# A change to a kernel

A Trainium2 kernel in raw Bass. Each change is traced through the code before it is run; then its result is given, and at the end why.

## The inputs

From the reference program:

~~~python
kernel_name = 'mk_xattn_ffn_d1_seqx_r8_9e6e47'
~~~

The reference program's inputs, by name, type and shape:

~~~text
x: float32 [16, 128, 256]
fside_S2_0: float32 [128]
ctx_2048: float32 [16, 128, 256]
L0_xattn_k: float32 [16, 256]
L0_ffn_Wg: float32 [16, 256]
L0_ffn_W1: float32 [16, 176, 256]
L0_ffn_W3: float32 [16, 176, 256]
L0_ffn_W2: float32 [16, 256, 176]
L0_ffn_Ws1: float32 [352, 256]
L0_ffn_Ws3: float32 [352, 256]
L0_ffn_Ws2: float32 [256, 352]
~~~

## The kernel

This version passes the check below. Parts that the changes do not touch are left out, as marked.

~~~python
from contextlib import ExitStack
import numpy as np
import concourse.bass as bass
from concourse import mybir
ALU = mybir.AluOpType
ACT = mybir.ActivationFunctionType
AX_X = mybir.AxisListType.X
F32 = mybir.dt.float32
BF16 = mybir.dt.bfloat16
I32 = mybir.dt.int32
U32 = mybir.dt.uint32
P = 128
B, D, L = 16, 128, 256
H, C = 16, 8
HH = H // 2
UNITS = B * D // P
LB = L // P
KV = HH * P
EPS = 1e-5
E, TOPK, G = 16, 4, 4
GE = E // G
TOP_G = 2
INTER = 176
HI = INTER // 2
# ... lines 25 to 31 stand in the diff
GT = 4
GROUPS = UNITS // GT
TB = GT
BATCHES = UNITS // TB
ROUTE0 = 6
# ... lines 37 to 43 stand in the diff
ROUND = float(3 << 22)
def build(nc, x_d, ctx_d, ctxt_d, ctxr_d, toep_d, bias_d, wg_d, w13_d, w2_d, ws13_d, ws2_d, out_d):
    rows_d = nc.dram_tensor("rows_scratch", ((E + 1) * REGION, ROW), F32, kind="Internal").ap()
    y_d = nc.dram_tensor("y_scratch", (TOPK * TOK + 2 * E * P, L), F32, kind="Internal").ap()
    with ExitStack() as ctx:
        def sb(name, shape, dt=F32):
            return ctx.enter_context(nc.sbuf_tensor(name, shape, dt))
        def sem(name):
            return ctx.enter_context(nc.semaphore(name))
        heads_ps = [ctx.enter_context(nc.psum_tensor(f"heads{i}", [P, 1024], F32)) for i in range(2)]
        bank = [heads_ps[i // 2][:, i % 2 * 512:(i % 2 + 1) * 512] for i in range(4)]
        bank += [ctx.enter_context(nc.psum_tensor(f"bank{i}", [P, 512], F32)) for i in range(4, 8)]
        w13 = sb("w13", [P, E, LB, 2 * INTER])
        ws13 = sb("ws13", [P, LB, 2, SW])
        ws2 = sb("ws2", [P, len(CHUNKS), L])
        w2 = sb("w2", [HI, E, 2, L])
# ... lines 60 to 70 left out
        resid = sb("resid", [P, UNITS, L])
        rows = sb("rows", [P, UNITS, ROW])
        xn_tr_all = sb("xn_tr_all", [P, UNITS, LB, P])
# ... lines 74 to 78 left out
        ident = sb("ident", [P, P])
# ... lines 80 to 83 left out
        before = sb("before", [P, P], BF16)
        ones = sb("ones", [P, P], BF16)
        low = sb("low", [P, G, G])
        io_e = sb("io_e", [P, E])
# ... lines 88 to 93 stand in the diff
        top_i = sb("top_i", [P, TB, 8], U32)
        sel_bf = sb("sel_bf", [P, UNITS, E], BF16)
# ... lines 96 to 101 stand in the diff
        wide_rep = ctx_rep[:].rearrange("p q h l -> p (q h l)")
        NE = TB * E
        SMALL = 160
        tmp = sb("route_tmp", [P, 13 * NE + SMALL])
# ... lines 106 to 111 stand in the diff
            cut[0] += n
            return tf[:, cut[0] - n:cut[0]]
        xg = [carve(ROW) for _ in range(DEPTH)]
        x_tr = [carve(L).rearrange("p (b n) -> p b n", b=LB) for _ in range(2)]
        act1 = [carve(INTER) for _ in range(2)]
        hid = [carve(INTER) for _ in range(2)]
        hid_tr = [carve(2 * P)[0:HI, :].rearrange("p (b n) -> p b n", b=2) for _ in range(2)]
        y_sb = [carve(L) for _ in range(DEPTH)]
        picked = carve(2 * DEPTH).rearrange("p (b i) -> p b i", i=2)
        act_s = [kv_flat[:, 3 * GT * P:4 * GT * P], prod[:, 0, 0:2, :].rearrange("p h l -> p (h l)")]
        hid_s = [mem.rearrange("p (c n) -> p c n", c=len(CHUNKS))
# ... lines 123 to 137 stand in the diff
        up_ps = [bank[i][:, 0:2 * INTER] for i in (0, 1)]
        ht_ps = [bank[i][0:HI, 0:2 * P].rearrange("p (b n) -> p b n", b=2) for i in (2, 3)]
        dn_ps = [bank[i][:, 0:L] for i in (4, 5)]
        xt_ps = [bank[i][:, 0:L].rearrange("p (b n) -> p b n", b=LB) for i in (6, 7)]
        wait_taken = sem("wait_taken")
        toep_in = [sem(f"toep_in{n}") for n in range(4)]
        bias_in, wg_in, wsh_in, w_in = sem("bias_in"), sem("wg_in"), sem("wsh_in"), sem("w_in")
        x_in = [sem(f"x_in{n}") for n in range(5)]
        ctr_in, cn_in, cr_in = ([sem(f"{n}{q}") for q in range(2)] for n in ("ctx_tr_in", "ctx_n_in", "ctx_rep_in"))
        const = sem("const")
        skipw_ready, sums_ready = sem("skipw_ready"), sem("sums_ready")
        m1, q1, e1, p1, b1 = sem("mean1"), sem("square1"), sem("vareps1"), sem("rstd1"), sem("shift1")
# ... lines 150 to 153 left out
        m2, q2, e2, p2, b2 = sem("mean2"), sem("square2"), sem("vareps2"), sem("rstd2"), sem("shift2")
        row_ready, xt_done, xnt_all = sem("row_ready"), sem("xt_done"), sem("xnt_all")
        logits_done, logits_ready = sem("logits_done"), sem("logits_ready")
        r = sem("route_step")
        counted, pad_ready, owners_ready, map_done = sem("counted"), sem("pad_ready"), sem("owners_ready"), sem("map_done")
        mx_sub, exp_done, sel_ready, rank_done, slots_ready, map_ready, placed = (
            sem("mx_sub"), sem("exp_done"), sem("sel_ready"), sem("rank_done"), sem("slots_ready"), sem("map_ready"), sem("placed"))
        scattered, padded = sem("scattered"), sem("padded")
        s_up, s_silu, s_hid, s_down = sem("shared_up"), sem("shared_silu"), sem("shared_hid"), sem("shared_down")
        rows_in = [sem(f"rows_in{b}") for b in range(DEPTH)]
        xtr_ps, xtr_ready, up_done, silu_done, hid_ready, ht_done, htr_ready, dn_done = (
            sem("xtr_ps"), sem("xtr_ready"), sem("up_done"), sem("silu_done"), sem("hid_ready"), sem("ht_done"),
# ... lines 166 to 172 stand in the diff
        def v_forward(q):
            part = v[:, q, :]
            return bass.AP(part.tensor, part.offset + P - 1, [list(part.ap[0]), [P, LB], [-1, P]])
        def at_least(eng, s, n):
            if isinstance(n, int) and n <= 0:
                return
# ... lines 179 to 193 stand in the diff
                sp.dma_start(resid[:, lo:hi, :], x_d[lo:hi].rearrange("u p l -> p u l")).then_inc(landed, 16)
            def load_tr(u):
                if u >= 2:
                    sp.wait_ge(kv_ready, u - 1)
                sp.dma_start(ctx_tr[:, u % 2, :, :].rearrange("p b n -> p (b n)"), ctxt_d[u]).then_inc(ctr_in[u % 2], 16)
            def load_n(u):
                if u >= 2:
                    sp.wait_ge(skip_ready, u - 1)
                    sp.wait_ge(vc_ready, u - 1)
                sp.dma_start(ctx_n[:, u % 2, :], ctx_d[u]).then_inc(cn_in[u % 2], 16)
# ... lines 204 to 242 left out
            sp.dma_start(rows_d[E * REGION:E * REGION + P], pad_row[:, 1, :]).then_inc(padded, 16)
            for e in range(E):
                at = sp.value_load(pad_at[0:1, e:e + 1], min_val=0, max_val=E * REGION)
                sp.dma_start(rows_d[bass.ds(at, P)], pad_row[:, 0, :]).then_inc(padded, 16)
            sp.wait_ge(map_ready, 1)
            sp.wait_ge(padded, 16 * (E + 1))
            def gather(t, b, before):
                if not (isinstance(t, int) and t < DEPTH):
                    sp.wait_ge(xtr_ps, t - (DEPTH - 1))
                    sp.wait_ge(taken, t - (DEPTH - 1))
                at = sp.value_load(tile_row[0:1, bass.ds(t, 1)], min_val=0, max_val=E * REGION)
# ... lines 254 to 264 stand in the diff
                for b in range(DEPTH):
                    sp.wait_ge(y_sent[b], sends[b])
                sp.dma_start(into.rearrange("p k u l -> p u (k l)"), y_v[:, bass.ds(u0, units), :]).then_inc(signal, 16)
            def store(i, u0, units):
                sp.wait_ge(finished, i + 1)
                sp.dma_start(out_d[bass.ds(u0, units)].rearrange("u p l -> p u l"), resid[:, bass.ds(u0, units), :]
                             ).then_inc(out_sent, 16)
            def gathers(m, lo, hi):
                for j in range(lo, hi):
                    gather(m * 8 + j, j % DEPTH, m * 2 + j // DEPTH)
# ... lines 275 to 304 stand in the diff
        @block.scalar
        def _(act):
            def moments(x, ln, u, m, sq, e):
# ... lines 308 to 409 left out
            def routed_step(t, b, before):
                p = b % 2
                silu(t, p)
                if not (isinstance(t, int) and t == LIVE - 1):
# ... lines 414 to 420 stand in the diff
        def _(pool):
            n = [0]
            def done(ins):
                n[0] += 1
                ins.then_inc(const, 1)
                pool.wait_ge(const, n[0])
# ... lines 427 to 457 left out
            def scatter(u, choices):
# ... lines 459 to 461 left out
                for k in choices:
                    pool.indirect_dma_start(
                        rows_d, bass.IndirectOffsetOnAxis(ap=slot_i[:, u, k:k + 1].bitcast(U32), axis=0),
                        rows[:, u, :], None).then_inc(scattered, 16)
            def routing_constants():
# ... lines 467 to 469 left out
                done(nc.gpsimd.memset(low[:], 1.0))
                done(nc.gpsimd.affine_select(out=low[:], in_=low[:], compare_op=ALU.is_gt, fill=0.0, base=0,
                                             pattern=[[1, G], [-1, G]], channel_multiplier=0))
                exact = dict(allow_small_or_imprecise_dtypes=True)
# ... lines 474 to 479 stand in the diff
                done(nc.gpsimd.memset(pad_row[:, :, 0:L + E], 0.0))
                done(nc.gpsimd.iota(pad_row[:, :, L + E:], [[E * P, 2], [P, E]], base=TOPK * TOK, channel_multiplier=1,
                                    **exact))
# ... lines 483 to 503 left out
            for u in range(UNITS - ROUTE0 - TB, UNITS):
                if u >= PACED:
                    pool.wait_ge(scattered, 16 * TOPK * u)
                scatter(u, range(TOPK))
            def send(t, b):
                pool.wait_ge(y_ready, t + 1)
                pool.wait_ge(dest_ready, t + 1)
                part(pool)
                pool.indirect_dma_start(
                    y_d, bass.IndirectOffsetOnAxis(ap=dest_i[b][:, 0:1].bitcast(U32), axis=0),
                    y_sb[b], None).then_inc(y_sent[b], 16)
# ... lines 515 to 522 stand in the diff
                dve.wait_ge(ctr_in[u % 2], 16 * (u // 2 + 1))
                dve.wait_ge(vt_ps, u + 1)
                if u >= 2:
                    dve.wait_ge(conv_done, 2 * (u - 1))
                nc.vector.tensor_tensor(
# ... lines 528 to 530 left out
                    .to_broadcast([P, LB * 2 * HH, C, C]), ALU.mult).then_inc(kv_ready, 1)
            def kv_half(par):
# ... lines 533 to 535 left out
                for blk in range(LB):
                    for m in range(2):
                        last = nc.vector.tensor_tensor(
# ... lines 539 to 573 left out
            def then(ins):
                n[0] += 1
                ins.then_inc(r, 1)
                dve.wait_ge(r, n[0])
# ... lines 578 to 603 left out
            def groups(b):
# ... lines 605 to 608 left out
                own = gm.unsqueeze(3).to_broadcast([P, TB, G, G])
# ... lines 610 to 623 left out
            def choose(b):
                for t in range(TB):
                    last = nc.vector.max(top8[:, t, :], te(5)[:, t, :])
                then(last)
                for t in range(TB):
                    last = nc.vector.max_index(top_i[:, t, :], top8[:, t, :], te(5)[:, t, :])
# ... lines 630 to 639 left out
            def places(b):
# ... lines 641 to 646 left out
                nc.vector.scalar_tensor_tensor(out[:, :, L + E:], te(8), 1.0,
                                               io_tok[:, tiles_of(b)].unsqueeze(2).to_broadcast([P, TB, E]),
                                               ALU.mult, ALU.add).then_inc(placed, 1)
# ... lines 650 to 653 left out
            def slots(b):
                wv = wide.rearrange("p (t k e) -> p t k e", k=TOPK, e=E)
                then(nc.vector.tensor_tensor(wv, onehot, te(2).unsqueeze(2).to_broadcast([P, TB, TOPK, E]),
                                             ALU.mult))
                slot_f = small(144, TB * TOPK)
                then(nc.vector.tensor_reduce(slot_f, wide.rearrange("p (n e) -> p n e", e=E), AX_X, ALU.add))
# ... lines 660 to 670 stand in the diff
                dve.wait_ge(counted, 1)
                then(nc.vector.tensor_copy(cnt, count_ps.rearrange("p t e -> p e t")))
                for at in range(0, E, TB):
                    last = nc.vector.tensor_tensor_scan(upto[:, at:at + TB, :].rearrange("p e u -> p (e u)"), go_on[:],
# ... lines 675 to 677 left out
                nc.vector.tensor_tensor(pad_at[:], upto[0:1, :, UNITS - 1], io_reg[0:1, :], ALU.add).then_inc(pad_ready, 1)
            def tile_starts():
                then(nc.vector.tensor_scalar(full, upto, 1.0 / P, ROUND, ALU.mult, ALU.add))
                then(nc.vector.tensor_scalar(full, full, ROUND, float(P), ALU.subtract, ALU.mult))
                then(nc.vector.tensor_tensor(short, full, upto, ALU.is_lt))
# ... lines 683 to 717 stand in the diff
                then(nc.vector.tensor_scalar(after, after, float(DEPTH), None, ALU.add))
                then(nc.vector.tensor_scalar(left, after, 1.0 / DEPTH, ROUND, ALU.mult, ALU.add))
                then(nc.vector.tensor_scalar(left, left, ROUND, float(DEPTH), ALU.subtract, ALU.mult))
                then(nc.vector.tensor_tensor(after, left, after, ALU.is_gt))
                then(nc.vector.scalar_tensor_tensor(left, after, -1.0 * DEPTH, left, ALU.mult, ALU.add))
                then(nc.vector.tensor_scalar(tile_row[:, TILES:].rearrange("p (i b) -> p i b", b=DEPTH), left, 16.0 / DEPTH, None,
# ... lines 724 to 730 stand in the diff
                b, stage = (u - ROUTE0) // TB, (u - ROUTE0) % TB
                if b >= 0 and stage == 0:
                    if b >= 1:
# ... lines 734 to 769 left out
            def hidden_shared(s):
                g, c = divmod(s, len(CHUNKS))
                rows_c = CHUNKS[c][1]
                dve.wait_ge(s_silu, s + 1)
                if g >= 2:
                    dve.wait_ge(s_down, GT * (g - 1))
                nc.vector.tensor_tensor(hid_s[g % 2][0:rows_c, c, :], act_s[s % 2][0:rows_c, :],
                                        bank[2 * (s % 2) + 1][0:rows_c, :], ALU.mult).then_inc(s_hid, 1)
            def add_z(u):
                dve.wait_ge(s_down, u + 1)
                nc.vector.tensor_tensor(resid[:, u, :], dn_ps[u % 2], resid[:, u, :], ALU.add).then_inc(z_added, 1)
            def take(t, b, before):
                src = xg[b]
                dve.wait_ge(rows_in[b], before * 16 + 16)
# ... lines 784 to 792 stand in the diff
            add_x(UNITS - 1)
            hidden_shared(0)
            keep_groups(2)
# ... lines 796 to 824 left out
            add_z(5)
            tile_starts()
            hidden_shared(7)
# ... lines 828 to 838 stand in the diff
            hidden_shared(10)
            hidden_shared(11)
            add_z(10)
# ... lines 842 to 844 left out
            def routed_step(t, b, before):
# ... lines 846 to 852 left out
            def add_part(i, to, mem, step):
                if step == 0:
                    nc.vector.tensor_tensor(mem[:, 0], mem[:, 0], mem[:, 1], ALU.add).then_inc(added, 1)
                if step == 1:
                    nc.vector.tensor_tensor(mem[:, 2], mem[:, 2], mem[:, 3], ALU.add).then_inc(added, 1)
                if step == 2:
                    dve.wait_ge(added, i * 3 + 2)
                    nc.vector.tensor_tensor(mem[:, 0], mem[:, 0], mem[:, 2], ALU.add).then_inc(added, 1)
                if step == 3:
                    dve.wait_ge(added, i * 3 + 3)
                    nc.vector.tensor_tensor(to, to, mem[:, 0], ALU.add).then_inc(finished, 1)
            def add_pair(i, u0, step):
# ... lines 865 to 892 stand in the diff
                pe.wait_ge(v_ready, u + 1)
                if u >= 1:
                    pe.wait_ge(kv_ready, u)
                for blk in range(LB):
                    last = nc.tensor.transpose(tr_ps[:, blk, :], v[:, u % 2, blk * P:(blk + 1) * P], ident[:])
                last.then_inc(vt_ps, 1)
            def convolve(u, par):
# ... lines 900 to 912 left out
                for i in range(HH // 2):
# ... lines 914 to 916 left out
                    last = nc.tensor.matmul(y_ps[par][:, i, P:], kv[:, q, 1, h * P:(h + 1) * P],
                                            toep[:, q * HH + h, 0:P], start=False, stop=True)
                last.then_inc(conv_done, 1)
            def sums(u, par):
# ... lines 921 to 925 left out
                for c in range(4):
                    last = nc.tensor.matmul(bank[4][32 * c:32 * c + 32, 0:L], sum_i[:, par, :],
# ... lines 928 to 936 left out
            def transpose_xn(u):
# ... lines 938 to 941 left out
                for blk in range(LB):
                    last = nc.tensor.transpose(xn_ps[:, blk, :], rows[:, u, blk * P:(blk + 1) * P], ident[:])
                last.then_inc(xt_done, 1)
            def router(u):
# ... lines 946 to 948 left out
                for blk in range(LB):
                    last = nc.tensor.matmul(logit_ps, xn_tr_all[:, u, blk, :], wg[:, blk, :],
                                            start=blk == 0, stop=blk == LB - 1)
                last.then_inc(logits_done, 1)
            def ranks(b):
# ... lines 954 to 960 left out
                for t in range(hi - 1):
                    to = max(t + 1, lo)
                    last = nc.tensor.matmul(rank_ps[b][:, to - lo:, :], ones[:],
# ... lines 964 to 988 left out
            def up(t, p, b):
                pe.reg_load(expert_of[b], tile_e[0:1, bass.ds(t, 1)])
                e = pe.snap(expert_of[b], min_val=0, max_val=E - 1)
# ... lines 992 to 997 stand in the diff
                                            start=blk == 0, stop=blk == LB - 1)
                last.then_inc(up_done, 1)
            def turn_h(w, p):
# ... lines 1001 to 1003 left out
                for c in range(2):
                    last = nc.tensor.transpose(ht_ps[p][:, c, :], hid[p][:, c * HI:(c + 1) * HI], ident[:])
                last.then_inc(ht_done, 1)
# ... lines 1007 to 1012 stand in the diff
                    last = nc.tensor.transpose(xt_ps[p][:, blk, :], src[:, blk * P:(blk + 1) * P], ident[:])
                last.then_inc(xtr_ps, 1)
            def tile_lists():
# ... lines 1016 to 1023 stand in the diff
                c0, rows_c = CHUNKS[c]
                if s >= 2:
                    pe.wait_ge(s_hid, s - 1)
                pe.wait_ge(xnt_all, GT * (g + 1))
                for w in range(2):
                    for blk in range(LB):
                        last = nc.tensor.matmul(
# ... lines 1031 to 1033 left out
                last.then_inc(s_up, 1)
            def down_shared(u):
                g, i = divmod(u, GT)
                pe.wait_ge(s_hid, len(CHUNKS) * (g + 1))
                if u >= 2:
                    pe.wait_ge(z_added, u - 1)
                for c, (_, rows_c) in enumerate(CHUNKS):
                    last = nc.tensor.matmul(dn_ps[u % 2], hid_s[g % 2][0:rows_c, c, i * P:(i + 1) * P],
                                            ws2[0:rows_c, c, :], start=c == 0, stop=c == len(CHUNKS) - 1)
                last.then_inc(s_down, 1)
            def down(t, p, b):
                e = pe.snap(expert_of[b], min_val=0, max_val=E - 1)
# ... lines 1046 to 1051 stand in the diff
                                            start=c == 0, stop=c == 1)
                last.then_inc(dn_done, 1)
            sums(UNITS - 1, 0)
# ... lines 1055 to 1088 left out
            def routed_step(t, b, before):
# ... lines 1090 to 1095 left out
                else:
                    if isinstance(t, int) and t < 4:
                        pe.wait_ge(z_added, UNITS - 3 + t)
# ... lines 1099 to 1105 stand in the diff
def kernel(x, fside_S2_0, ctx_2048, L0_xattn_k, L0_ffn_Wg, L0_ffn_W1, L0_ffn_W3, L0_ffn_W2, L0_ffn_Ws1, L0_ffn_Ws3,
           L0_ffn_Ws2):
    import concourse.bacc as bacc
# ... lines 1109 to 1132 left out
    ins = [nc.dram_tensor(n, a.shape, mybir.dt.from_np(a.dtype), kind="ExternalInput").ap() for n, a in arrays.items()]
# ... lines 1134 to 1138 left out
~~~

## The check

Each version is built for the chip and then run in the instruction-level simulator with its race detector on. The run must end, and the outputs must be finite and agree with the reference within bounds. A version can fail by a data race, a semaphore race, a deadlock, NaN or inf, wrong values, a read of memory that it has not written, or a refusal by the build. The simulator fills memory that was never written with NaN and refuses most reads of bytes that still belong to an earlier tile.

## Change 1, to the kernel above

~~~diff
--- before.py
+++ after.py
@@ -25,7 +25,9 @@
 NSH = 2
 TOK = B * D
 REGION = TOK + P
-TILES = TOK * TOPK // P + E
+TILES = TOK * TOPK // P + E // 2
+MIXED0, MIXED = 16, E // 2
+HALF = P // 2
 ROW = L + 2 * E
 SW = NSH * INTER
 CHUNKS = tuple((c, min(P, SW - c)) for c in range(0, SW, P))
@@ -37,7 +39,7 @@
 WARM_UP = 22
 WARM_ON = 10
 DEPTH = 4
-LIVE = TILES - 1
+LIVE = TILES
 PAIRS = UNITS // 2 - 1
 SPANS = tuple((2 * i, 2) for i in range(PAIRS)) + ((UNITS - 2, 1), (UNITS - 1, 1))
 PACED = 8
@@ -88,6 +90,7 @@
         go_on = sb("go_on", [P, TB * E])
         io_tok = sb("io_tok", [P, UNITS])
         io_p = sb("io_p", [P, 1])
+        io_2e = sb("io_2e", [P, MIXED])
         io_reg = sb("io_reg", [P, E])
         pad_row = sb("pad_row", [P, 2, ROW])
         top8 = sb("top8", [P, TB, 8])
@@ -96,6 +99,8 @@
         slot_i = sb("slot_i", [P, UNITS, TOPK], I32)
         tile_e = sb("tile_e", [1, TILES], I32)
         tile_need = sb("tile_need", [1, 2 * DEPTH], I32)
+        other_e = sb("other_e", [1, MIXED], I32)
+        other_row = sb("other_row", [1, MIXED], I32)
         tile_row = sb("tile_row", [1, TILES + len(SPANS) * DEPTH], I32)
         pad_at = sb("pad_at", [1, E], I32)
         kv_flat = kv[:].rearrange("p q b n -> p (q b n)")
@@ -106,6 +111,7 @@
         UE = UNITS * E
         by_expert = [kv_flat[:, 2048 + i * UE:2048 + (i + 1) * UE].rearrange("p (e u) -> p e u", u=UNITS) for i in range(5)]
         by_unit = [kv_flat[:, 2048 + i * UE:2048 + (i + 1) * UE].rearrange("p (u e) -> p u e", e=E) for i in range(5, 8)]
+        by_unit += [wide_rep[:, i * UE:(i + 1) * UE].rearrange("p (u e) -> p u e", e=E) for i in range(8)]
         tf = toep[:].rearrange("p h l -> p (h l)")
         cut = [0]
         def carve(n):
@@ -123,15 +129,25 @@
                  for mem in (wide_rep[:, 2560:2560 + 3 * GT * P], kv_flat[:, 0:3 * GT * P])]
         dest_i = [sb(f"dest_i{i}", [P, 1], I32) for i in range(DEPTH)]
         back = prod[:].rearrange("p g h l -> p (g h l)").rearrange("p (u k l) -> p k u l", k=TOPK, u=2)
-        back_last = [wide_rep[:, i * TOPK * L:(i + 1) * TOPK * L].rearrange("p (u k l) -> p k u l", k=TOPK, u=1)
-                     for i in range(2)]
+        xn_flat = xn_tr_all[:].rearrange("p u b n -> p (u b n)")
+        PAIR = 2 * TOPK * L
+        back_last = [wide_rep[:, i * PAIR:(i + 1) * PAIR].rearrange("p (u k l) -> p k u l", k=TOPK, u=2) for i in range(2)]
+        back_last += [xn_flat[:, i * TOPK * L:(i + 1) * TOPK * L].rearrange("p (u k l) -> p k u l", k=TOPK, u=1)
+                      for i in range(2)]
+        W13, W2 = LB * 2 * INTER, 2 * L
+        other_mem = ([xn_flat[:, i * (W13 + W2):(i + 1) * (W13 + W2)] for i in range(3)]
+                     + [ws13[:].rearrange("p b w n -> p (b w n)")[:, 0:W13 + W2]]
+                     + [kv_flat[:, i * (W13 + W2):(i + 1) * (W13 + W2)] for i in range(3)]
+                     + [rows[:].rearrange("p u r -> p (u r)")[:, 0:W13 + W2]])
+        other_w13 = [mem[:, 0:W13].rearrange("p (b n) -> p b n", b=LB) for mem in other_mem]
+        other_w2 = [mem[0:HI, W13:W13 + W2].rearrange("p (c n) -> p c n", c=2) for mem in other_mem]
         y_ps = [mem[:, :].rearrange("p (h l) -> p h l", l=L) for mem in heads_ps]
         o_ps = bank[4][:, 0:L]
         g_ps = bank[5][:, 0:L]
         tr_ps = bank[6][:, 0:L].rearrange("p (b n) -> p b n", b=LB)
         xn_ps = bank[7][:, 0:L].rearrange("p (b n) -> p b n", b=LB)
         logit_ps = bank[7][:, 256:256 + E]
-        map_ps = [bank[7][0:1, at:at + TILES] for at in (0, TILES, 2 * TILES)]
+        map_ps = [bank[7][0:1, at:at + TILES] for at in range(0, 5 * TILES, TILES)]
         rank_ps = [bank[i][:, at:at + NE].rearrange("p (t e) -> p t e", e=E) for i, at in
                    ((5, 256), (5, 256), (6, 0), (6, NE))]
         count_ps = bank[6][:, 256:256 + UNITS * E].rearrange("p (t e) -> p t e", e=E)
@@ -166,7 +182,9 @@
             sem("htr_ready"), sem("dn_done"))
         taken, dest_ready, z_added, y_ready = sem("taken"), sem("dest_ready"), sem("z_added"), sem("y_ready")
         y_sent = [sem(f"y_sent{b}") for b in range(DEPTH)]
-        back_in, last_in = sem("back_in"), [sem(f"last_in{i}") for i in range(2)]
+        back_in, last_in = sem("back_in"), [sem(f"last_in{i}") for i in range(4)]
+        other_in = [sem(f"other_in{g}") for g in range(MIXED)]
+        others_in = [sem(f"others_in{b}") for b in range(DEPTH)]
         added, finished = sem("added"), sem("finished")
         out_sent = sem("out_sent")
         block = ctx.enter_context(nc.Block())
@@ -179,15 +197,19 @@
             eng.wait_ge(s, n)
         def part(eng):
             eng.sem_inc(wait_taken, 1)
-        def routed(eng, step):
+        def routed(eng, step, until):
             for t in range(2 * DEPTH):
                 step(t, t % DEPTH, t // DEPTH)
-            with eng.Fori(2, LIVE // DEPTH) as it:
+            for t in range(2 * DEPTH, until):
+                step(t, t % DEPTH, t // DEPTH)
+            with eng.Fori(until // DEPTH, LIVE // DEPTH - 1) as it:
                 for b in range(DEPTH):
                     step(it * DEPTH + b, b, it)
-            for t in range(LIVE // DEPTH * DEPTH, LIVE):
+            for t in range(LIVE - DEPTH, LIVE):
                 step(t, t % DEPTH, t // DEPTH)
-        C_IDENT, C_SUM, C_BLOCKS, C_ALL = 4, 5, 8, 20
+        def is_mixed(t):
+            return isinstance(t, int) and MIXED0 <= t < MIXED0 + MIXED
+        C_IDENT, C_SUM, C_BLOCKS, C_ALL = 4, 5, 8, 21
         @block.sync
         def _(sp):
             def load_x(lo, hi, landed):
@@ -254,11 +276,26 @@
                 if isinstance(t, int) and t < 2 * DEPTH:
                     need = sp.value_load(tile_need[0:1, t:t + 1], min_val=16 * TOPK * PACED, max_val=16 * TOPK * UNITS)
                     sp.wait_ge(scattered, need)
-                sp.dma_start(xg[b], rows_d[bass.ds(at, P)]).then_inc(rows_in[b], 16)
+                if is_mixed(t):
+                    sp.dma_start(xg[b][0:HALF], rows_d[bass.ds(at, HALF)]).then_inc(rows_in[b], 16)
+                    also = sp.value_load(other_row[0:1, t - MIXED0:t - MIXED0 + 1], min_val=0, max_val=E * REGION + HALF)
+                    sp.dma_start(xg[b][HALF:P], rows_d[bass.ds(also, HALF)]).then_inc(others_in[b], 16)
+                else:
+                    sp.dma_start(xg[b], rows_d[bass.ds(at, P)]).then_inc(rows_in[b], 16)
+            def load_other(g):
+                if g < 4:
+                    sp.wait_ge(s_up, GROUPS * len(CHUNKS))
+                elif g < 7:
+                    sp.wait_ge(s_down, UNITS)
+                e = sp.value_load(other_e[0:1, g:g + 1], min_val=0, max_val=E - 1)
+                sp.dma_start(other_w13[g].rearrange("p b n -> p (b n)"),
+                             w13_d[:, bass.ds(e, 1), :, :].rearrange("p a b n -> p (a b n)")).then_inc(other_in[g], 16)
+                sp.dma_start(other_w2[g].rearrange("p c n -> p (c n)"),
+                             w2_d[:, bass.ds(e, 1), :, :].rearrange("p a b n -> p (a b n)")).then_inc(other_in[g], 16)
             y_v = y_d[0:TOPK * TOK].rearrange("(u p k) l -> p u (k l)", k=TOPK, p=P)
             def sends_of(i, b):
                 return sp.value_load(tile_row[0:1, bass.ds(i * DEPTH + (TILES + b), 1)],
-                                     min_val=16, max_val=16 * (TILES // DEPTH))
+                                     min_val=16, max_val=16 * (LIVE // DEPTH))
             def read_back(i, u0, units, into, signal, sends=None):
                 if sends is None:
                     sends = [sends_of(i, b) for b in range(DEPTH)]
@@ -275,30 +312,29 @@
             for t in range(2 * DEPTH):
                 gather(t, t % DEPTH, t // DEPTH)
             sp.wait_ge(scattered, 16 * TOPK * UNITS)
-            with sp.Fori(1, 3) as m:
-                gathers(m, 0, 8)
-            gathers(3, 0, 3)
+            for g in range(MIXED):
+                gathers(1, g, g + 1)
+                load_other(g)
+            gathers(2, 0, 8)
+            gathers(3, 0, 8)
+            for b in range(DEPTH):
+                gathers(4, b, b + 1)
             read_back(0, 0, 2, back, back_in)
-            gathers(3, 3, 8)
-            with sp.Fori(4, 9) as m:
+            gathers(4, 4, 8)
+            with sp.Fori(5, 9) as m:
                 sends = []
                 for b in range(DEPTH):
                     gathers(m, b, b + 1)
-                    sends.append(sends_of(m - 3, b))
-                store(m - 4, m * 2 - 8, 2)
-                read_back(m - 3, m * 2 - 6, 2, back, back_in, sends)
+                    sends.append(sends_of(m - 4, b))
+                store(m - 5, m * 2 - 10, 2)
+                read_back(m - 4, m * 2 - 8, 2, back, back_in, sends)
                 gathers(m, 4, 8)
-            gathers(9, 0, 2)
-            store(5, 10, 2)
-            gathers(9, 2, 3)
-            read_back(6, 12, 2, back, back_in)
-            gathers(9, 3, 5)
-            read_back(7, 14, 1, back_last[0], last_in[0])
-            gathers(9, 5, 7)
-            read_back(8, 15, 1, back_last[1], last_in[1])
-            store(6, 12, 2)
-            store(7, 14, 1)
-            store(8, 15, 1)
+            for i in range(4):
+                read_back(5 + i, SPANS[5 + i][0], SPANS[5 + i][1], back_last[i], last_in[i])
+                if i == 0:
+                    store(4, 8, 2)
+            for i in range(4):
+                store(5 + i, SPANS[5 + i][0], SPANS[5 + i][1])
             sp.wait_ge(out_sent, 16 * len(SPANS))
             for b in range(DEPTH):
                 sp.wait_ge(y_sent[b], 16 * ((LIVE - 1 - b) // DEPTH + 1))
@@ -414,7 +450,7 @@
                     src_tr(t + 1, 1 - p)
                 if not (isinstance(t, int) and t < 2):
                     store_y(t - 2, p, (b - 2) % DEPTH, before if b >= 2 else before - 1)
-            routed(act, routed_step)
+            routed(act, routed_step, 2 * DEPTH)
             for t in range(LIVE - 2, LIVE):
                 store_y(t, t % 2, t % DEPTH, t // DEPTH)
         @block.gpsimd
@@ -474,6 +510,7 @@
                 done(nc.gpsimd.iota(io_e[:], [[1, E]], base=0, channel_multiplier=0, **exact))
                 done(nc.gpsimd.iota(io_tok[:], [[TOPK * P, UNITS]], base=-1, channel_multiplier=TOPK, **exact))
                 done(nc.gpsimd.iota(io_p[:], [[1, 1]], base=0, channel_multiplier=1, **exact))
+                done(nc.gpsimd.iota(io_2e[:], [[2, MIXED]], base=0, channel_multiplier=0, **exact))
                 done(nc.gpsimd.iota(io_reg[:], [[REGION, E]], base=0, channel_multiplier=0, **exact))
                 done(nc.gpsimd.memset(go_on[:], 1.0))
                 done(nc.gpsimd.memset(go_on[:].rearrange("p (t e) -> p t e", e=E)[:, :, 0:1], 0.0))
@@ -515,8 +552,6 @@
             with pool.Fori(0, LIVE // DEPTH) as it:
                 for b in range(DEPTH):
                     send(it * DEPTH + b, b)
-            for t in range(LIVE // DEPTH * DEPTH, LIVE):
-                send(t, t % DEPTH)
         @block.vector
         def _(dve):
             def kv_blocks(u):
@@ -660,11 +695,14 @@
                 nc.vector.tensor_copy(slot_i[:, tiles_of(b), :].rearrange("p t k -> p (t k)"), slot_f
                                       ).then_inc(slots_ready, 1)
             cnt, upto, full, short, first = by_expert
-            starts, place_of, owns = by_unit
+            starts, place_of, owns, alone, alone_of, owns_other, t0, t1, t2, t3 = by_unit[0:10]
             own = [tmp[:, i:i + 1] for i in range(8)]
+            lists = [tmp[:, i:i + 1] for i in range(8, 13)]
+            late, mixed, mine, sole, full_end, alone_end, blocks_of, dead_e = (tmp[:, i:i + 1] for i in range(16, 24))
             of_expert, so_far = tmp[:, 256:256 + E], tmp[:, 256 + E:256 + E + UNITS]
-            need = tmp[0:1, 16:16 + len(SPANS)]
-            after, left = (tmp[0:1, at:at + len(SPANS) * DEPTH].rearrange("p (i b) -> p i b", b=DEPTH) for at in (32, 96))
+            enough = tmp[:, 32:32 + MIXED]
+            need, full_to, alone_to, past = (tmp[0:1, 64 + i * 16:64 + i * 16 + len(SPANS)] for i in range(4))
+            after, left = (tmp[0:1, at:at + len(SPANS) * DEPTH].rearrange("p (i b) -> p i b", b=DEPTH) for at in (128, 192))
             def in_units(m):
                 return m.rearrange("p e u -> p u e")
             def rows_per_expert():
@@ -683,35 +721,81 @@
                 then(nc.vector.scalar_tensor_tensor(first, short, float(P), full, ALU.mult, ALU.add))
                 then(nc.vector.scalar_tensor_tensor(full, first, float(-P), cnt, ALU.add, ALU.add))
                 then(nc.vector.tensor_tensor(starts, in_units(full), in_units(upto), ALU.is_ge))
+                all_rows = upto[:, :, UNITS - 1:UNITS].to_broadcast([P, E, UNITS])
+                then(nc.vector.scalar_tensor_tensor(short, first, -1.0 * HALF, all_rows, ALU.add, ALU.is_ge))
+                then(nc.vector.tensor_tensor(alone, in_units(short), starts, ALU.mult))
+                then(nc.vector.tensor_tensor(starts, starts, alone, ALU.subtract))
+            def one_row(m):
+                return m.rearrange("p u e -> p (u e)")
             def tile_places():
-                then(nc.vector.tensor_tensor_scan(place_of.rearrange("p u e -> p (u e)"),
-                                                  go_on[:, 1:2].to_broadcast([P, UE]),
-                                                  starts.rearrange("p u e -> p (u e)"), -1.0, ALU.mult, ALU.add))
-                then(nc.vector.scalar_tensor_tensor(owns, place_of, io_p[:], starts, ALU.is_equal, ALU.mult))
+                nc.vector.tensor_tensor_scan(one_row(place_of), go_on[:, 1:2].to_broadcast([P, UE]), one_row(starts), -1.0,
+                                             ALU.mult, ALU.add)
+                then(nc.vector.tensor_tensor_scan(one_row(alone_of), go_on[:, 1:2].to_broadcast([P, UE]), one_row(alone), 0.0,
+                                                  ALU.mult, ALU.add))
+            def mixed_places():
+                then(nc.vector.tensor_scalar(enough, io_2e[:], alone_of[:, UNITS - 1, E - 1:E], None, ALU.is_lt))
+                then(nc.vector.tensor_reduce(blocks_of, enough, AX_X, ALU.add))
+                nc.vector.tensor_scalar(mixed, io_p[:], MIXED0 - 0.5, None, ALU.is_gt)
+                then(nc.vector.scalar_tensor_tensor(late, io_p[:], -1.0 * MIXED0, blocks_of, ALU.add, ALU.is_ge))
+                nc.vector.scalar_tensor_tensor(mine, late, blocks_of, io_p[:], ALU.mult, ALU.subtract)
+                then(nc.vector.tensor_tensor(mixed, mixed, late, ALU.subtract))
+                then(nc.vector.scalar_tensor_tensor(mine, mixed, 1024.0, mine, ALU.mult, ALU.subtract))
+                then(nc.vector.tensor_scalar(sole, io_p[:], 2.0, 1.0 - 2 * MIXED0, ALU.mult, ALU.add))
+                then(nc.vector.tensor_scalar(own[7], sole, 1.0, None, ALU.add))
             def tile_owners():
-                a, c = (m.rearrange("p e u -> p (e u)").rearrange("p (u e) -> p u e", e=E) for m in (full, short))
-                nc.vector.tensor_tensor(a, owns, io_e[:].unsqueeze(1).to_broadcast([P, UNITS, E]), ALU.mult)
-                then(nc.vector.scalar_tensor_tensor(c, in_units(first), -1.0 * (P + E * REGION), owns, ALU.add, ALU.mult))
-                nc.vector.tensor_reduce(own[0], a.rearrange("p u e -> p (u e)"), AX_X, ALU.add)
-                nc.vector.tensor_reduce(own[1], c.rearrange("p u e -> p (u e)"), AX_X, ALU.add)
-                then(nc.vector.scalar_tensor_tensor(own[2], io_p[:], -1.0, place_of[:, UNITS - 1, E - 1:E],
-                                                    ALU.add, ALU.subtract))
+                then(nc.vector.scalar_tensor_tensor(owns, place_of, mine, starts, ALU.is_equal, ALU.mult))
+                nc.vector.scalar_tensor_tensor(t0, alone_of, sole, alone, ALU.is_equal, ALU.mult)
+                then(nc.vector.scalar_tensor_tensor(t1, alone_of, own[7], alone, ALU.is_equal, ALU.mult))
+                nc.vector.tensor_reduce(own[2], one_row(t1), AX_X, ALU.add)
+                nc.vector.tensor_tensor(owns_other, owns, t1, ALU.add)
+                then(nc.vector.tensor_tensor(owns, owns, t0, ALU.add))
+                every = io_e[:].unsqueeze(1).to_broadcast([P, UNITS, E])
+                for i, who in enumerate((owns, owns_other)):
+                    nc.vector.tensor_tensor(t0 if i == 0 else t2, who, every, ALU.mult)
+                    last = nc.vector.scalar_tensor_tensor(t1 if i == 0 else t3, in_units(first), -1.0 * (P + E * REGION), who,
+                                                          ALU.add, ALU.mult)
+                    then(last)
+                nc.vector.tensor_reduce(own[0], one_row(t0), AX_X, ALU.add)
+                nc.vector.tensor_reduce(own[1], one_row(t1), AX_X, ALU.add)
+                nc.vector.tensor_reduce(own[3], one_row(t2), AX_X, ALU.add)
+                nc.vector.tensor_reduce(own[4], one_row(t3), AX_X, ALU.add)
+                nc.vector.tensor_reduce(own[5], one_row(owns), AX_X, ALU.add)
+                then(nc.vector.tensor_reduce(own[6], one_row(owns_other), AX_X, ALU.add))
+            def tile_lists_of():
+                past_full = float(TOK * TOPK // P)
+                then(nc.vector.tensor_scalar(dead_e, io_p[:], past_full - 0.5, None, ALU.is_gt))
+                nc.vector.tensor_scalar(own[7], io_p[:], past_full + E - 1, None, ALU.subtract)
+                nc.vector.tensor_scalar(lists[0], own[5], -1.0, 1.0, ALU.mult, ALU.add)
+                then(nc.vector.tensor_scalar(lists[3], own[6], -1.0, 1.0, ALU.mult, ALU.add))
+                then(nc.vector.tensor_tensor(dead_e, dead_e, own[7], ALU.mult))
+                then(nc.vector.tensor_scalar(dead_e, dead_e, E - 1.0, None, ALU.add))
+                nc.vector.scalar_tensor_tensor(lists[0], lists[0], dead_e, own[0], ALU.mult, ALU.add)
+                nc.vector.scalar_tensor_tensor(lists[3], lists[3], dead_e, own[3], ALU.mult, ALU.add)
+                nc.vector.scalar_tensor_tensor(lists[1], own[0], float(REGION), own[1], ALU.mult, ALU.add)
+                nc.vector.scalar_tensor_tensor(lists[4], own[3], float(REGION), own[4], ALU.mult, ALU.add)
                 nc.vector.tensor_scalar(of_expert, io_e[:], own[0], None, ALU.is_equal)
-                nc.vector.scalar_tensor_tensor(own[3], own[2], 0.0, own[0], ALU.max, ALU.add)
-                nc.vector.tensor_scalar(own[6], own[1], float(P + E * REGION), None, ALU.add)
-                then(nc.vector.scalar_tensor_tensor(own[4], own[0], float(REGION), own[1], ALU.mult, ALU.add))
+                nc.vector.tensor_scalar(own[7], own[2], -1.0 * HALF, float(HALF), ALU.mult, ALU.add)
+                then(nc.vector.tensor_scalar(own[6], own[1], float(P + E * REGION), None, ALU.add))
+                then(nc.vector.tensor_tensor(lists[4], lists[4], own[7], ALU.add))
             def tile_ends():
                 a = full.rearrange("p e u -> p (e u)").rearrange("p (u e) -> p u e", e=E)
                 then(nc.vector.tensor_tensor(a, in_units(upto), of_expert.unsqueeze(1).to_broadcast([P, UNITS, E]), ALU.mult))
                 then(nc.vector.tensor_reduce(so_far, a, AX_X, ALU.add))
                 then(nc.vector.tensor_scalar(so_far, so_far, own[6], None, ALU.is_lt))
                 then(nc.vector.tensor_reduce(own[7], so_far, AX_X, ALU.add))
-                nc.vector.tensor_scalar(own[5], own[7], float(PACED - 1), float(UNITS - 1), ALU.max, ALU.min
+                nc.vector.tensor_scalar(lists[2], own[7], float(PACED - 1), float(UNITS - 1), ALU.max, ALU.min
                                         ).then_inc(owners_ready, 1)
             def last_sends():
                 for (u0, units), at in zip(SPANS, range(len(SPANS))):
-                    last = nc.vector.tensor_copy(need[:, at:at + 1], place_of[0:1, u0 + units - 1, E - 1:E])
+                    nc.vector.tensor_copy(full_to[:, at:at + 1], place_of[0:1, u0 + units - 1, E - 1:E])
+                    last = nc.vector.tensor_copy(alone_to[:, at:at + 1], alone_of[0:1, u0 + units - 1, E - 1:E])
                 then(last)
+                then(nc.vector.tensor_scalar(past, full_to, MIXED0 - 0.5, None, ALU.is_gt))
+                then(nc.vector.scalar_tensor_tensor(need, past, blocks_of[0:1], full_to, ALU.mult, ALU.add))
+                then(nc.vector.tensor_scalar(past, alone_to, 0.5, None, ALU.is_gt))
+                then(nc.vector.tensor_scalar(alone_to, blocks_of[0:1].to_broadcast([1, len(SPANS)]), MIXED0 - 1.0, None, ALU.add))
+                then(nc.vector.tensor_tensor(past, past, alone_to, ALU.mult))
+                then(nc.vector.tensor_tensor(need, need, past, ALU.max))
                 then(nc.vector.tensor_tensor(after, need.unsqueeze(2).to_broadcast([1, len(SPANS), DEPTH]),
                                              io_e[0:1, 0:DEPTH].unsqueeze(1).to_broadcast([1, len(SPANS), DEPTH]),
                                              ALU.subtract))
@@ -724,7 +808,10 @@
                                              ALU.mult))
             def tile_map():
                 dve.wait_ge(map_done, 1)
-                then(nc.vector.tensor_copy(tile_e[:], map_ps[0]))
+                nc.vector.tensor_copy(tile_e[:], map_ps[0])
+                some = slice(MIXED0, MIXED0 + MIXED)
+                nc.vector.tensor_copy(other_e[:], map_ps[3][:, some])
+                then(nc.vector.tensor_scalar(other_row[:], map_ps[4][:, some], float(E * REGION), None, ALU.add))
                 nc.vector.tensor_scalar(tile_need[:], map_ps[2][:, 0:2 * DEPTH], 1.0, 16.0 * TOPK, ALU.add, ALU.mult)
                 nc.vector.tensor_scalar(tile_row[:, 0:TILES], map_ps[1], float(E * REGION), None, ALU.add).then_inc(map_ready, 1)
             for u in range(UNITS):
@@ -784,9 +871,14 @@
                 if not (isinstance(t, int) and t < DEPTH):
                     dve.wait_ge(dest_ready, t + (1 - DEPTH))
                 e = dve.value_load(tile_e[0:1, bass.ds(t, 1)], min_val=0, max_val=E - 1)
-                nc.vector.tensor_copy(picked[:, b, :].unsqueeze(2),
-                                      src[:, L:].rearrange("p (i e) -> p i e", e=E)[:, :, bass.ds(e, 1)]
-                                      ).then_inc(taken, 1)
+                gates = src[:, L:].rearrange("p (i e) -> p i e", e=E)
+                if is_mixed(t):
+                    dve.wait_ge(others_in[b], (t - MIXED0) // DEPTH * 16 + 16)
+                    nc.vector.tensor_copy(picked[0:HALF, b, :].unsqueeze(2), gates[0:HALF, :, bass.ds(e, 1)])
+                    e = dve.value_load(other_e[0:1, t - MIXED0:t - MIXED0 + 1], min_val=0, max_val=E - 1)
+                    nc.vector.tensor_copy(picked[HALF:P, b, :].unsqueeze(2), gates[HALF:P, :, bass.ds(e, 1)]).then_inc(taken, 1)
+                else:
+                    nc.vector.tensor_copy(picked[:, b, :].unsqueeze(2), gates[:, :, bass.ds(e, 1)]).then_inc(taken, 1)
             def place(t, b, before):
                 at_least(dve, y_sent[b], before * 16)
                 nc.vector.tensor_copy(dest_i[b][:, 0:1], picked[:, b, 1:2]).then_inc(dest_ready, 1)
@@ -828,11 +920,13 @@
             add_z(6)
             add_z(7)
             tile_places()
+            mixed_places()
+            hidden_shared(8)
             tile_owners()
-            hidden_shared(8)
+            tile_lists_of()
             tile_ends()
+            hidden_shared(9)
             last_sends()
-            hidden_shared(9)
             tile_map()
             add_z(8)
             add_z(9)
@@ -865,28 +959,24 @@
                 if step == 0:
                     dve.wait_ge(back_in, i * 16 + 16)
                 add_part(i, resid[:, bass.ds(u0, 2), :], back, step)
-            def add_last(i, steps):
-                for step in steps:
-                    if step == 0:
-                        dve.wait_ge(last_in[i], 16)
-                    add_part(PAIRS + i, resid[:, 2 * PAIRS + i:2 * PAIRS + i + 1, :], back_last[i], step)
+            def add_last(i):
+                u0, units = SPANS[5 + i]
+                dve.wait_ge(last_in[i], 16)
+                for step in range(TOPK):
+                    add_part(5 + i, resid[:, u0:u0 + units, :], back_last[i], step)
             def steps(m, lo, hi, pair=None, u0=None):
                 for j in range(lo, hi):
                     routed_step(m * 8 + j, j % DEPTH, m * 2 + j // DEPTH)
                     if pair is not None and 1 <= j <= 4:
                         add_pair(pair, u0, j - 1)
-            steps(0, 0, 8)
-            with dve.Fori(1, 3) as m:
+            for m in range(4):
                 steps(m, 0, 8)
-            steps(3, 0, 8, 0, 0)
-            with dve.Fori(4, 9) as m:
-                steps(m, 0, 8, m - 3, m * 2 - 6)
-            steps(9, 0, 6, 6, 12)
-            add_last(0, (0, 1))
-            steps(9, 6, 7)
-            add_last(0, (2, 3))
+            with dve.Fori(4, 8) as m:
+                steps(m, 0, 8, m - 4, m * 2 - 8)
+            steps(8, 0, 8, 4, 8)
             copy_h(LIVE - 1, (LIVE - 1) % 2)
-            add_last(1, range(TOPK))
+            for i in range(4):
+                add_last(i)
         @block.tensor
         def _(pe):
             def transpose_v(u):
@@ -992,6 +1082,17 @@
                 if not (isinstance(t, int) and t < 2):
                     pe.wait_ge(hid_ready, t - 1)
                 pe.wait_ge(xtr_ready, t + 1)
+                if is_mixed(t):
+                    g = t - MIXED0
+                    pe.wait_ge(other_in[g], 32)
+                    for blk in range(LB):
+                        nc.tensor.matmul(up_ps[p][0:HALF], x_tr[p][:, blk, 0:HALF],
+                                         w13[:, bass.ds(e, 1), blk, :].rearrange("p a n -> p (a n)"),
+                                         start=blk == 0, stop=blk == LB - 1)
+                        last = nc.tensor.matmul(up_ps[p][HALF:P], x_tr[p][:, blk, HALF:P], other_w13[g][:, blk, :],
+                                                start=blk == 0, stop=blk == LB - 1)
+                    last.then_inc(up_done, 1)
+                    return
                 for blk in range(LB):
                     last = nc.tensor.matmul(up_ps[p], x_tr[p][:, blk, :],
                                             w13[:, bass.ds(e, 1), blk, :].rearrange("p a n -> p (a n)"),
@@ -1007,6 +1108,8 @@
             def turn_x(t, p, b, before):
                 src = xg[b]
                 pe.wait_ge(rows_in[b], before * 16 + 16)
+                if is_mixed(t):
+                    pe.wait_ge(others_in[b], (t - MIXED0) // DEPTH * 16 + 16)
                 if not (isinstance(t, int) and t < 2):
                     pe.wait_ge(xtr_ready, t - 1)
                 for blk in range(LB):
@@ -1016,8 +1119,8 @@
                 pe.wait_ge(owners_ready, 1)
                 pe.wait_ge(logits_ready, UNITS)
                 pe.wait_ge(xnt_all, UNITS)
-                for i in range(3):
-                    last = nc.tensor.transpose(map_ps[i], tmp[0:TILES, 3 + i:4 + i], ident[0:TILES, 0:TILES])
+                for i in range(5):
+                    last = nc.tensor.transpose(map_ps[i], tmp[0:TILES, 8 + i:9 + i], ident[0:TILES, 0:TILES])
                 last.then_inc(map_done, 1)
             def up_shared(s):
                 g, c = divmod(s, len(CHUNKS))
@@ -1046,6 +1149,15 @@
                 if not (isinstance(t, int) and t < 2):
                     pe.wait_ge(y_ready, t - 1)
                 pe.wait_ge(htr_ready, t + 1)
+                if is_mixed(t):
+                    for c in range(2):
+                        nc.tensor.matmul(dn_ps[p][0:HALF], hid_tr[p][:, c, 0:HALF],
+                                         w2[:, bass.ds(e, 1), c, :].rearrange("p a n -> p (a n)"),
+                                         start=c == 0, stop=c == 1)
+                        last = nc.tensor.matmul(dn_ps[p][HALF:P], hid_tr[p][:, c, HALF:P], other_w2[t - MIXED0][:, c, :],
+                                                start=c == 0, stop=c == 1)
+                    last.then_inc(dn_done, 1)
+                    return
                 for c in range(2):
                     last = nc.tensor.matmul(dn_ps[p], hid_tr[p][:, c, :],
                                             w2[:, bass.ds(e, 1), c, :].rearrange("p a n -> p (a n)"),
@@ -1099,7 +1211,7 @@
                     down(t - 2, p, (b - 2) % DEPTH)
                 if not (isinstance(t, int) and t == 0):
                     turn_h(t - 1, 1 - p)
-            routed(pe, routed_step)
+            routed(pe, routed_step, MIXED0 + MIXED + DEPTH)
             turn_h(LIVE - 1, (LIVE - 1) % 2)
             for t in range(LIVE - 2, LIVE):
                 down(t, t % 2, t % DEPTH)
~~~

### Trace

1. The diff, hunk by hunk.
 - Constants: TILES goes from 64+16=80 to 64+8=72. MIXED0=16, MIXED=8 and HALF=64 are new, and LIVE=72.
 - SBUF: `io_2e`, `other_e` and `other_row` are new. `by_unit` gains slices of `wide_rep`.
 - Overlays: `back_last` has four entries. `other_mem` has eight overlays, on `xn_tr_all`, `ws13`, `kv` and `rows`. `map_ps` has five rows in bank 7.
 - Semaphores: `last_in` has 4, `other_in` 8, `others_in` 4.
 - `routed` takes `until`, and C_ALL=21.
 - SP: half gathers, `load_other`, and a new read-back schedule.
 - ACT and Pool: loop bounds. Pool also gets one more constant.
 - DVE: new tile lists, `take` in halves, new final adds.
 - PE: mixed `up`/`down`, five list transposes.

2. Sizes. `map_ps` ends at column 5*72=360 of 512. It overlaps `logit_ps` (256:272), but `tile_lists` waits `logits_ready, UNITS`. In `tmp`, own is 0..7, lists 8..12, flags 16..23, `enough` 32..39, four rows from 64, `after` 128..163, `left` 192..227, `of_expert` from 256; none overlap, and `tmp` has 832+160 columns. PE takes columns 8+i, which are the lists. SBUF growth is about 96 bytes less the 64 saved by shorter `tile_e` and `tile_row`.

3. Constant count. Is C_ALL=21 right? Exactly one `done(...)` is added, for `io_2e`, next to `io_p`, and 20 becomes 21.

4. Loop bounds. ACT: 0..7, Fori(2,17) for 8..67, then 68..71. PE: until=16+8+4=28, so 0..27 are static, Fori(7,17) gives 28..67, then 68..71. Pool: 18*4=72. DVE: m=0..3 static (0..31), Fori(4,8) for 32..63, then 64..71. SP: 0..7, 8..15, 16..31, 32..35, 36..39, Fori(5,9) for 40..71. Mixed tiles 16..23 are Python integers on SP, DVE and PE, so `is_mixed` sees them.

5. Tile numbering. `alone` marks a final tile of at most 64 rows: `first` is start+128, so first-64>=total. `blocks_of` is ceil(alone/2), counting 2j<total. `mine` is 1024*mixed + p - late*blocks: p=15 gives 15; a mixed p gives above 1024, so no match; later p gives p-blocks. `sole`=2(p-16)+1 and `own[7]`=sole+1 meet the 1-based `alone_of`. At p=15 they are -1 and 0, and an alone mark has `alone_of`>=1, so nothing matches.
 Count: with 16 alone tails there are at most 64 full plus 8 blocks; with more big remainders the floors fall by more. 72 suffices, and at least 64 tiles are always live.

6. Dead or missing halves. Could two scatters hit one DRAM row? Dead tiles are p=64..71 with `dead_e`=p-79+15=p-64, thus 0..7, distinct. A missing second half (odd alone count) has p<64 and gets expert 15, reading rows E*REGION+64 onward, whose destinations are 8192+2048+15*128+64..., apart from the dead ones. Partial tails use the first pad block of their own expert, and each expert has one tail. Rows stay below 12288. A full tile standing in a mixed slot gets own[2]=0, so +64 and the same expert: its second half is correct.

7. DVE order inside the lists. In `tile_owners`, `owns_other` reads `owns` before the next instruction replaces it; `t1` is reduced into own[2] before its rewrite, with a `then` between. `own[7]` is rewritten in `tile_lists_of` only after a `then`. In-place `lists[0]` follows a `then` for its `dead_e`. Several producers carry no increment and rest on the next `then`. The Trainium skill's vector-engine page warns that program order alone does not make a read-after-write safe but that a semaphore or an intervening operation removes the staleness; here a later same-queue instruction is waited on, and DVE is strict FIFO. Closed.

8. `wide_rep` 0..1792 as DVE scratch: `hid_s[0]` starts at 2560, so no overlap. Earlier readers of `ctx_rep` are in lines left out; the tile lists come after routing.

9. Overlay loads. Each is 704+512=1216 columns.
 - g 0..2, `xn_flat`, 3648 of 4096: wait s_up>=4*3=12, the final read by `up_shared`; router reads ended before `logits_ready`.
 - g 3, `ws13`, 1216 of 1408: same wait.
 - g 4..6, `kv_flat` 0..3648: wait s_down>=16, covering `hid_s[1]` and `act_s[0]`. `by_expert` and `place_of` are there too; DVE's final read of them is in `last_sends`, before `map_ready`, which SP waited on.
 - g 7, `rows`: SP has waited scattered 16*4*16; the PE transposes ended before `xnt_all`.
 Deadlock? `s_down` does not depend on tiles 8 and up: `z_added` 16 is already needed at t=3.

10. Semaphores. `other_in[g]` gets 16+16 and is waited at 32, so no partial total satisfies it. `others_in[b]`: t=16 waits 16, t=20 waits 32. The second DMA into xg[b] for t=20 follows the `xtr_ps` and `taken` waits for t=16, so at most one increment is in flight. `rows_in[b]` stays at one per tile.

11. PE mixed matmuls. Output partitions 0..63 and 64..127 of one bank, starts interleaved. Does the second start clear the first's bits? The Trainium skill's PSUM page puts the zero region at bank × written quadrants, so 0-1 and 2-3 are independent. Start partition 64 is a legal column tile, and both use the same rows. `down` has K=88 on both operands, since `other_w2` is mem[0:HI]. Legal.

12. `take` in halves: partitions 0..63 then 64..127, source and output in matching quadrants. Only the second copy increments `taken`; the first precedes it on the strict-FIFO DVE queue.

13. Read-back timing. Pair i involves 1024(i+1) rows, at most 8(i+1)+15 tiles, last full index 8i+22, plus 8 blocks = 8i+30; the alone tiles end at 23. `past` and `max` compute this. SP has gathered to 8(i+4)+3=8i+35 before waiting. DVE waits at step 8m+1 with m=i+4, needing tile 8m-2 sent. The old bound was 8i+22 with m=i+3, also 8m-2, so the lag is unchanged. i=0: tile 30 against 35 gathered. i=4: tile 62 against 67. No cycle shows.
 `back` reuse: store(m-5) waits finished m-4 before read_back(m-4). SP at m=5 needs finished 1, reached at DVE step 36, already gathered.

14. The end. read_back 5..8 use SPANS (10,2),(12,2),(14,1),(15,1), with four separate buffers: `wide_rep` 0..4096 and `xn_flat` 0..2048. The latter covers overlays 0 and 1, whose last PE reads are tiles 16 and 17. Does the wait order these? `y_sent` of the needed late tiles follows their `down`, which follows those on PE. `hid_s[0]` ended before `s_down` 16. `added` waits (5+i)*3+2 follow the same sequence, and `finished` reaches 9. The final `y_sent` waits are 16*18.

15. Weighing. No step reached a fault. The riskiest new access is the weight load over `kv_flat` and `xn_tr_all`; it closes by `sp.wait_ge(s_down, UNITS)`, `sp.wait_ge(s_up, GROUPS * len(CHUNKS))` and the earlier `map_ready` wait. The remaining doubt is the lines left out around `ctx_rep`. The forecast is a pass.

Verdict before the run: it passes the check (chance of passing: 77 in 100).

### Result

The version passed the check. It also gave the right result on a Trainium2 chip.

## Why change 1 passed

A near version failed with a semaphore race:

~~~text
SemaphoreRace: PE (I-8427) waits for semaphore $194 other_in >= 32, which can be met by SP (I-655) (incremented it to 32) and also by SP (I-906) (incremented it to 256): on hardware the wait may pass after either.
~~~

From that version to this one:

~~~diff
--- before.py
+++ after.py
@@ -184,5 +184,6 @@
         y_sent = [sem(f"y_sent{b}") for b in range(DEPTH)]
         back_in, last_in = sem("back_in"), [sem(f"last_in{i}") for i in range(4)]
-        other_in, others_in = sem("other_in"), [sem(f"others_in{b}") for b in range(DEPTH)]
+        other_in = [sem(f"other_in{g}") for g in range(MIXED)]
+        others_in = [sem(f"others_in{b}") for b in range(DEPTH)]
         added, finished = sem("added"), sem("finished")
         out_sent = sem("out_sent")
@@ -289,7 +290,7 @@
                 e = sp.value_load(other_e[0:1, g:g + 1], min_val=0, max_val=E - 1)
                 sp.dma_start(other_w13[g].rearrange("p b n -> p (b n)"),
-                             w13_d[:, bass.ds(e, 1), :, :].rearrange("p a b n -> p (a b n)")).then_inc(other_in, 16)
+                             w13_d[:, bass.ds(e, 1), :, :].rearrange("p a b n -> p (a b n)")).then_inc(other_in[g], 16)
                 sp.dma_start(other_w2[g].rearrange("p c n -> p (c n)"),
-                             w2_d[:, bass.ds(e, 1), :, :].rearrange("p a b n -> p (a b n)")).then_inc(other_in, 16)
+                             w2_d[:, bass.ds(e, 1), :, :].rearrange("p a b n -> p (a b n)")).then_inc(other_in[g], 16)
             y_v = y_d[0:TOPK * TOK].rearrange("(u p k) l -> p u (k l)", k=TOPK, p=P)
             def sends_of(i, b):
@@ -1084,5 +1085,5 @@
                 if is_mixed(t):
                     g = t - MIXED0
-                    pe.wait_ge(other_in, 32 * (g + 1))
+                    pe.wait_ge(other_in[g], 32)
                     for blk in range(LB):
                         nc.tensor.matmul(up_ps[p][0:HALF], x_tr[p][:, blk, 0:HALF],
~~~

The riskiest new access is PE reading the second expert's weights from `other_w13[g]` and `other_w2[g]`. Two SP DMAs fill them in `load_other`. Each `other_in[g]` receives exactly those two increments of 16, so `pe.wait_ge(other_in[g], 32)` can be met only when both have landed.

The near version had one `other_in` for eight loads, 8*32 = 256 in all, with `pe.wait_ge(other_in, 32 * (g + 1))`. Its message names a PE wait for 32 that SP (I-655) could meet, and SP (I-906), at 256, could also meet. The printed code shows why: `load_other(7)` follows no gather later than that of tile 15, which waits `xtr_ps` and `taken` at 12. No printed wait makes a load follow PE's `up` of tile 16, and SP waits nowhere for an earlier load's own increments on `other_in`, so several loads may be in flight together.

The deciding rule comes from the message. The Trainium skill's DMA page agrees: in-flight DMAs sharing a semaphore can fill a count before an earlier one has landed, hence one semaphore per slot. Stale weights from the near version on a chip: not run.

Before the overlays are overwritten, waits on `s_up` at 12, `s_down` at 16, `map_ready` and `scattered` retire the old users. `others_in[b]` may be reused because gather t waits for `xtr_ps` and `taken` at t-3.

The trace in hindsight. The forecast was right. Step 10 decided it: "`other_in[g]` gets 16+16 and is waited at 32, so no partial total satisfies it" is the property the near version lacked, though the final step ranked the overlay loads as riskiest instead. The recounts hold: 72 tiles, 1216 columns per overlay, need up to 8i+30 against 8i+35 gathered, 18 sends per buffer. Step 8 rested on left-out lines for the readers of `ctx_rep`, and step 3 on unseen uses of the constants. The passing run settles the `ctx_rep` doubt for the simulator's detector; the chip run shows a right result there.

To carry over. When a change adds several DMA loads that may be in flight together, check that each other load's increment on a waited semaphore is ordered after the wait or after the increments that the wait counts; otherwise add such an order or give each load slot its own semaphore.
